# A change to a kernel

A Trainium2 kernel in raw Bass. Each change is traced through the code before it is run; then its result is given, and at the end why.

## The inputs

From the reference program:

~~~python
kernel_name = 'mk_flamingo_gated_d1_seqx_r2_ee2f4d'
~~~

The reference program's inputs, by name, type and shape:

~~~text
x: float32 [2, 2048, 512]
ctx_1024: float32 [2, 77, 512]
g_xattn: float32 [1]
g_ffn: float32 [1]
L0_xattn_Wq: float32 [512, 512]
L0_xattn_bq: float32 [512]
L0_xattn_Wk: float32 [512, 512]
L0_xattn_bk: float32 [512]
L0_xattn_Wv: float32 [512, 512]
L0_xattn_bv: float32 [512]
L0_xattn_Wo: float32 [512, 512]
L0_xattn_bo: float32 [512]
L0_ffn_w1: float32 [2048, 512]
L0_ffn_b1: float32 [2048]
L0_ffn_w2: float32 [512, 2048]
L0_ffn_b2: float32 [512]
~~~

## The kernel

This version passes the check below. Parts that the changes do not touch are left out, as marked.

~~~python
from contextlib import ExitStack
import concourse.bass as bass
from concourse import mybir
F32 = mybir.dt.float32
F32R = mybir.dt.float32r
BF16 = mybir.dt.bfloat16
INT8 = mybir.dt.int8
ALU = mybir.AluOpType
ACT = mybir.ActivationFunctionType
AX = mybir.AxisListType
RMAX = bass.bass_isa.ReduceOp.max
P = 128
D = 512
KD = D // P
HEADS = 16
DK = D // HEADS
B = 2
S = 2048
NK = 77
F = 2048
MF = F // P
CH = 512
TT = CH // P
NT = B * S // P
NC = B * S // CH
# ... lines 26 to 28 left out
MQ = 4
KEPT = 2
# ... lines 31 to 33 left out
MAGIC = 1.5 * 2.0**23
def apart(eng):
    eng.nop(nofuse=True)
class Shared:
    pass
def program(nc, x, ctx_t, wq_t, wk_t, wv_t, wo_t, bq, bk, bv, bo, w1_t, b1, w2_t, b2, g_xattn, g_ffn,
            eye, group_ones, out):
    with ExitStack() as whole:
        def keep(name, shape, dt=F32):
            return whole.enter_context(nc.sbuf_tensor(name, shape, dt))
        def sem(name):
            return whole.enter_context(nc.semaphore(name))
        sh = Shared()
        sh.x1 = keep("x1", [P, NT, D])
        sh.w1_i8 = keep("w1_i8", [P, KD, F], INT8)
        sh.ident = keep("ident", [P, P])
        sh.ident_b = keep("ident_b", [P, P], BF16)
        sh.b1 = keep("b1_sb", [P, MF])
        sh.b2 = keep("b2_sb", [P, D])
        sh.gate = keep("gate", [P, 2])
        sh.mean2 = keep("mean2", [P, NT])
        sh.rstd2 = keep("rstd2", [P, NT])
        sh.amax2 = keep("amax2", [P, NT])
        sh.sw1 = keep("sw1", [P, 1])
        sh.sw2 = keep("sw2", [P, 1])
        sh.hmax = keep("hmax", [P, NC // 2 * MF])
        sh.x1_out = sem("x1_out")
        sh.h_in = [[sem(f"h_in{s}_{q}") for q in range(MF // MQ)] for s in range(2)]
        sh.x1_in = [sem(f"x1_in{s}") for s in range(2)]
        sh.ps = whole.enter_context(nc.psum_tensor("ps", [P, 8, 512], F32))
        sh.x1_dram = nc.dram_tensor("x1_dram", [NC, P, TT, D], F32, kind="Internal").ap()
        sh.h_dram = nc.dram_tensor("h_dram", [NC - KEPT, P, MF, CH], F32, kind="Internal").ap()
        with ExitStack() as attn:
            def sb(name, shape, dt=F32):
                return attn.enter_context(nc.sbuf_tensor(name, shape, dt))
# ... lines 69 to 83 left out
        with ExitStack() as mlp:
            sh.w2_q = mlp.enter_context(nc.sbuf_tensor("w2_q", [P, MF, D], BF16))
            sh.h_sb = mlp.enter_context(nc.sbuf_tensor("h_sb", [P, 2, MF // MQ, MQ, CH], F32))
            sh.xo = mlp.enter_context(nc.sbuf_tensor("xo", [P, 2, TT, D], F32))
            hidden(nc, sem, sh, w2_t)
            output(nc, sem, sh, out)
def attention(nc, sem, sh, x, ctx_t, wq_t, wk_t, wv_t, wo_t, bq, bk, bv, bo, w1_t, b1, b2, g_xattn, g_ffn,
              eye, group_ones):
    ps, x1, prob, v = sh.ps, sh.x1, sh.prob, sh.v
    k_hi, k_lo, wq_hi, wq_lo, wo_hi, wo_lo = sh.k_hi, sh.k_lo, sh.wq_hi, sh.wq_lo, sh.wo_hi, sh.wo_lo
    x_v = x.rearrange("(c t p) d -> c p t d", p=P, t=TT)
    with ExitStack() as own:
        def sb(name, shape, dt=F32):
            return own.enter_context(nc.sbuf_tensor(name, shape, dt))
# ... lines 98 to 136 left out
        v_in = sem("v_in")
# ... lines 138 to 207 left out
        with nc.Block() as block:
            @block.sync
            def _(sp):
# ... lines 211 to 221 left out
                sp.dma_start(wv_raw, slices(wv_t)).then_inc(v_in, 16)
                sp.dma_start(bv_sb[:], row(bv).to_broadcast([P, D])).then_inc(v_in, 16)
                sp.dma_start(sh.ones_g[:], group_ones).then_inc(v_in, 16)
# ... lines 225 to 245 left out
                with sp.Fori(1, NC) as c:
# ... lines 247 to 250 left out
                    sp.dma_start(sh.x1_dram[bass.ds(c, 1), :, :, :].rearrange("o p t d -> p (o t) d"),
                                 x1[:, bass.ds(c * TT, TT), :]).then_inc(x1_out, 16)
                sp.wait_ge(late_in, 32)
            @block.tensor
            def _(pe):
                def transposes(c, t):
                    pe.wait_ge(xn_on, TT * c + t + 1)
                    if not is_step(c, 0) or t:
                        pe.wait_ge(xt_lo_on, TT * c + t)
                    for k in range(KD):
                        mm = nc.tensor.transpose(ps[:, W0, k * P:(k + 1) * P], xn[:, t % 2, k * P:(k + 1) * P],
                                                 sh.ident[:])
                    mm.then_inc(xt_mm, 1)
                def project_q(c, m):
# ... lines 265 to 268 left out
                    for j, (w, r, k) in enumerate(terms):
                        mm = nc.tensor.matmul(ps[:, W0 if m % 2 == 0 else W1, :], w[:, k, m * P:(m + 1) * P],
                                              r[:, k, :], start=(j == 0), stop=(j == len(terms) - 1))
                    mm.then_inc(q_mm, 1)
                def scores_by_token(c, m):
# ... lines 274 to 278 left out
                    for t in range(TT):
                        mm = nc.tensor.matmul(ps[:, t, 0:4 * NK], q_hi[:, m, t * P:(t + 1) * P],
                                              k_hi[:, 4 * m:4 * m + 4, :].rearrange("p h n -> p (h n)"),
                                              start=True, stop=True)
                    mm.then_inc(smax_mm, 1)
                def transpose_max(c):
                    pe.wait_ge(smax_on, KD * c + KD)
                    pe.wait_ge(q_lo_on, KD * c + 3)
                    for t in range(TT):
                        mm = nc.tensor.transpose(ps[0:HEADS, W0, t * P:(t + 1) * P], neg_max[:, t, :], sh.ident[:])
                    mm.then_inc(nmt_mm, 1)
                def scores_by_key(c, p):
                    if p >= 2:
                        pe.wait_ge(exp_on, PAIRS * c + p - 1)
                    if p == 0:
                        pe.wait_ge(q_lo_on, KD * c + KD)
                    for s in range(2):
                        h = 2 * p + s
                        o = ps[0:NK, 2 * (p % 2) + s, :]
                        nc.tensor.matmul(o, k_hi[:, h, :], q_hi[:, h // 4, :], start=True, stop=False)
                        nc.tensor.matmul(o, k_hi[:, h, :], q_lo[:, h // 4, :], start=False, stop=False)
                        nc.tensor.matmul(o, k_lo[:, h, :], q_hi[:, h // 4, :], start=False, stop=False)
                    if p == 0:
                        pe.wait_ge(nmt_on, c + 1)
                    for s in range(2):
                        h = 2 * p + s
                        mm = nc.tensor.matmul(ps[0:NK, 2 * (p % 2) + s, :],
                                              sh.eye16[:, h:h + 1].to_broadcast([HEADS, NK]), neg_max_t[:, :],
                                              start=False, stop=True)
                    mm.then_inc(s_mm, 1)
                def values(c, b, g):
                    pe.wait_ge(exp_on, PAIRS * c + 2 * g + 2)
                    pe.wait_ge(c_on, GROUPS * c + g)
                    for r in range(4):
                        h = 4 * g + r
                        mm = nc.tensor.matmul(ps[DK * r:DK * (r + 1), BC, :], v[:, b, h * DK:(h + 1) * DK],
                                              prob[:, (h // 2) % SLOTS, (h % 2) * CH:(h % 2 + 1) * CH],
                                              start=True, stop=True)
                    mm.then_inc(av_mm, 1)
                def sums(c, g):
                    if g == 0:
                        pe.wait_ge(rsum_on, c)
                    for r in range(4):
                        h = 4 * g + r
                        mm = nc.tensor.matmul(ps[DK * r:DK * (r + 1), BS, :], sh.ones_g[:, g, :],
                                              prob[:, (h // 2) % SLOTS, (h % 2) * CH:(h % 2 + 1) * CH],
                                              start=(g == 0), stop=(g == GROUPS - 1))
                    mm.then_inc(sum_mm, 1)
                def project_out(c, t):
# ... lines 328 to 333 left out
                    for j, (a, w, k) in enumerate(terms):
                        mm = nc.tensor.matmul(ps[:, W1, :], a[:, k, t * P:(t + 1) * P], w[:, k, :],
                                              start=(j == 0), stop=(j == len(terms) - 1))
                    mm.then_inc(o_mm, 1)
                def body(i, b, b_prev, prev, nxt):
                    if nxt is None:
                        values(i - 1, b_prev, GROUPS - 1)
                        sums(i - 1, GROUPS - 1)
                        for k in range(KD):
                            pe.wait_ge(c_lo_on, GROUPS * (i - 1) + k + 1)
                            for t in range(TT):
                                for a, w in ((c_hi, wo_hi), (c_hi, wo_lo), (c_lo, wo_hi)):
                                    mm = nc.tensor.matmul(ps[:, t, :], a[:, k, t * P:(t + 1) * P], w[:, k, :],
                                                          start=(k == 0 and a is c_hi and w is wo_hi),
                                                          stop=(k == KD - 1 and a is c_lo))
                                if k == KD - 1:
                                    mm.then_inc(o_mm, 1)
# ... lines 351 to 353 left out
                    if prev:
                        pe.wait_ge(x1_on, TT * (i - 1))
                    project_q(i, 1)
                    if not prev or b != b_prev:
# ... lines 358 to 363 left out
                    if prev:
                        values(i - 1, b_prev, GROUPS - 1)
                    scores_by_token(i, 3)
                    if prev:
                        sums(i - 1, GROUPS - 1)
                    transpose_max(i)
                    scores_by_key(i, 0)
                    scores_by_key(i, 1)
                    scores_by_key(i, 2)
                    if is_step(i, 0):
                        pe.wait_ge(v_on, B)
                        pe.wait_ge(padded, 2)
                    values(i, b, 0)
                    sums(i, 0)
                    scores_by_key(i, 3)
                    scores_by_key(i, 4)
                    values(i, b, 1)
                    sums(i, 1)
                    if nxt:
                        pe.wait_ge(nmt_on, i + 1)
                        transposes(i + 1, 0)
                    if prev:
                        pe.wait_ge(q_lo_on, KD * i + 4)
                        project_out(i - 1, 0)
                    scores_by_key(i, 5)
                    if nxt:
                        transposes(i + 1, 1)
                    if prev:
                        project_out(i - 1, 1)
                    scores_by_key(i, 6)
                    values(i, b, 2)
                    sums(i, 2)
                    if nxt:
                        transposes(i + 1, 2)
                    if prev:
                        project_out(i - 1, 2)
                    scores_by_key(i, 7)
                    if nxt:
                        transposes(i + 1, 3)
                    if prev:
                        project_out(i - 1, 3)
                pe.wait_ge(ident_in, 16)
                for t in range(TT):
                    transposes(0, t)
                pe.wait_ge(k_in, 48)
                for m in range(GROUPS):
                    for k in range(KD):
                        mm = nc.tensor.matmul(ps[:, m, 0:B * NK], wk_raw[:, k, m * P:(m + 1) * P], ctx_sb[:, k, :],
                                              start=(k == 0), stop=(k == KD - 1))
                    mm.then_inc(k_mm, 1)
                pe.wait_ge(v_in, 48)
                for b in range(B):
                    for k in range(KD):
                        mm = nc.tensor.matmul(ps[0:NK, BC + b, :], ctx_sb[:, k, b * NK:(b + 1) * NK],
                                              wv_raw[:, k, :], start=(k == 0), stop=(k == KD - 1))
                    mm.then_inc(v_mm, 1)
                pe.wait_ge(w_lo_on, 1)
                pe.wait_ge(idents_on, 1)
                body(0, 0, 0, False, True)
                pe.wait_ge(w_lo_on, 2)
                body(1, 0, 0, True, True)
                with pe.Fori(2, NC // B) as i:
                    body(i, 0, 0, True, True)
                body(NC // B, 1, 0, True, True)
                with pe.Fori(NC // B + 1, NC - 1) as i:
                    body(i, 1, 1, True, True)
                body(NC - 1, 1, 1, True, False)
                body(NC, 1, 1, True, None)
            @block.scalar
            def _(act):
                def split_k(b):
                    if b:
                        act.wait_ge(s_mm, PAIRS * (NC // B))
# ... lines 437 to 443 left out
                def xt_high(c, t):
                    act.wait_ge(xt_mm, TT * c + t + 1)
                    nc.scalar.copy(xt_hi[:, :, t * P:(t + 1) * P],
                                   ps[:, W0, :].rearrange("p (k n) -> p k n", k=KD)).then_inc(xt_hi_on, 1)
                def exponentials(c, p):
                    act.wait_ge(s_mm, PAIRS * c + p + 1)
                    act.wait_ge(sum_mm, GROUPS * c + (0 if p < SLOTS else (p - SLOTS) // 2 + 1))
                    nc.scalar.activation(prob[0:NK, p % SLOTS, :].rearrange("p (s n) -> p s n", s=2),
                                         ps[0:NK, 2 * (p % 2):2 * (p % 2) + 2, :], ACT.Exp).then_inc(exp_on, 1)
                def c_copy(c, g, prev):
                    act.wait_ge(av_mm, GROUPS * c + g + 1)
                    if prev:
                        act.wait_ge(c_lo_on, GROUPS * (c - 1) + g + 1)
                    nc.scalar.copy(c_sb[:, g, :], ps[:, BC, :]).then_inc(c_on, 1)
# ... lines 458 to 460 left out
                def round_w1(k):
                    act.wait_ge(w1max_on, KD + 2)
                    nc.scalar.activation(w1_raw[:, k, :], w1_raw[:, k, :], ACT.Copy, bias=MAGIC,
                                         scale=wmax[:, 2:3]).then_inc(w1_rounded, 1)
                def body(i, b, b_prev, prev, nxt):
                    if nxt is None:
# ... lines 467 to 470 left out
                    if prev and b != b_prev:
                        split_k(b)
                    for m in range(KD):
                        act.wait_ge(q_mm, KD * i + m + 1)
                        nc.scalar.activation(q_hi[:, m, :], ps[:, W0 if m % 2 == 0 else W1, :], ACT.Identity,
                                             bias=sh.bq[:, m:m + 1]).then_inc(q_hi_on, 1)
                    if prev:
                        c_copy(i - 1, GROUPS - 1, not is_step(i, 1))
                    act.wait_ge(nmt_mm, i + 1)
                    nc.scalar.copy(neg_max_t[:, :], ps[0:HEADS, W0, :]).then_inc(nmt_on, 1)
                    exponentials(i, 0)
                    exponentials(i, 1)
                    if prev:
                        c_high(i - 1, 0)
                    exponentials(i, 2)
                    if prev:
                        c_high(i - 1, 1)
                    if not prev:
                        act.wait_ge(v_mm, B)
                    c_copy(i, 0, prev)
                    exponentials(i, 3)
                    if prev:
                        c_high(i - 1, 2)
                    exponentials(i, 4)
                    if prev:
                        c_high(i - 1, 3)
                    c_copy(i, 1, prev)
                    if nxt:
                        xt_high(i + 1, 0)
                    if is_step(i, 1):
                        round_w1(0)
                    exponentials(i, 5)
                    if nxt:
                        xt_high(i + 1, 1)
                    if is_step(i, 1):
                        round_w1(1)
                    exponentials(i, 6)
                    c_copy(i, 2, prev)
                    if nxt:
                        xt_high(i + 1, 2)
                    if is_step(i, 1):
                        round_w1(2)
                    exponentials(i, 7)
                    if nxt:
# ... lines 515 to 528 left out
            def _(dve):
                def split_k(b):
                    if b:
                        dve.wait_ge(s_mm, PAIRS * (NC // B))
                    for r in range(4):
# ... lines 534 to 537 left out
                        last = nc.vector.tensor_tensor(lo, sh.k_t[q, :, b * NK:(b + 1) * NK], hi, ALU.subtract)
# ... lines 539 to 543 left out
                def stats1(c, t):
                    if t == 0:
                        dve.wait_ge(x_in, 16 * c + 16)
                        apart(dve)
                    nc.vector.bn_stats(st1[:, t, :], x1[:, tile(c, t), :]).then_inc(ln1_stats, 1)
                    dve.wait_ge(ln1_stats, TT * c + t + 1)
                    apart(dve)
                    nc.vector.bn_aggr(mv1[:, t, :], st1[:, t, :]).then_inc(ln1_aggr, 1)
                def tile(c, t):
                    return c * TT + t if isinstance(c, int) else bass.ds(c * TT + t, 1)
# ... lines 554 to 562 left out
                def xt_low(c, t):
                    dve.wait_ge(xt_hi_on, TT * c + t + 1)
                    cols = slice(t * P, (t + 1) * P)
                    nc.vector.tensor_tensor(xt_lo[:, :, cols], ps[:, W0, :].rearrange("p (k n) -> p k n", k=KD),
                                            xt_hi[:, :, cols].bitcast(F32), ALU.subtract).then_inc(xt_lo_on, 1)
                def q_low(c, m):
                    dve.wait_ge(q_hi_on, KD * c + m + 1)
                    nc.vector.scalar_tensor_tensor(q_lo[:, m, :], ps[:, W0 if m % 2 == 0 else W1, :],
                                                   sh.bq[:, m:m + 1], q_hi[:, m, :].bitcast(F32), ALU.add,
                                                   ALU.subtract).then_inc(q_lo_on, 1)
                def token_max(c, m):
                    dve.wait_ge(smax_mm, KD * c + m + 1)
                    nc.vector.tensor_reduce(neg_max[:, :, 4 * m:4 * m + 4],
                                            ps[:, 0:TT, 0:4 * NK].rearrange("p t (h n) -> p t h n", n=NK),
                                            AX.X, ALU.max, negate=True).then_inc(smax_on, 1)
                def divide(c, g):
# ... lines 579 to 581 left out
                    apart(dve)
# ... lines 583 to 585 left out
                def reciprocals(c):
                    dve.wait_ge(sum_mm, GROUPS * c + GROUPS)
                    dve.wait_ge(cn_on, GROUPS * c)
                    nc.vector.reciprocal(rsum[:], ps[:, BS, :]).then_inc(rsum_on, 1)
                def residual(c, t, bank):
# ... lines 591 to 594 left out
                    nc.vector.scalar_tensor_tensor(xa, ps[:, bank, :], sh.gate[:, 0:1], xa, ALU.mult,
                                                   ALU.add).then_inc(x1_on, 1)
                def stats2(c, t):
                    n_ = TT * c + t
                    xa = flat(x1[:, tile(c, t), :])
                    dve.wait_ge(x1_on, n_ + 1)
                    apart(dve)
                    nc.vector.bn_stats(st2[:], xa).then_inc(ln2_stats, 1)
                    dve.wait_ge(ln2_stats, n_ + 1)
                    if t == 0:
                        dve.wait_ge(ln2_rstd, c)
                    apart(dve)
                    nc.vector.bn_aggr(mv2[:, t, :], st2[:]).then_inc(ln2_aggr, 1)
                    dve.wait_ge(ln2_aggr, n_ + 1)
                    nc.vector.tensor_scalar(cen[:], xa, mv2[:, t, 0:1], None, ALU.subtract).then_inc(ln2_cen, 1)
                    dve.wait_ge(ln2_cen, n_ + 1)
                    am = sh.amax2[:, n_:n_ + 1] if isinstance(n_, int) else sh.amax2[:, bass.ds(n_, 1)]
                    nc.vector.tensor_reduce(am, cen[:], AX.X, ALU.max,
                                            apply_absolute_value=True).then_inc(ln2_amax, 1)
# ... lines 614 to 617 left out
                def body(i, b, b_prev, prev, nxt):
                    first = is_step(i, 0)
                    stats_due = prev and not is_step(i, 1)
                    if nxt is None:
                        stats2(i - 2, 3)
# ... lines 623 to 625 left out
                        for t in range(TT):
                            residual(i - 1, t, t)
                            stats2(i - 1, t)
                        return
                    if prev and b != b_prev:
                        split_k(b)
                    q_low(i, 0)
                    q_low(i, 1)
                    token_max(i, 0)
                    if stats_due:
                        stats2(i - 2, 3)
                    q_low(i, 2)
                    token_max(i, 1)
                    q_low(i, 3)
                    token_max(i, 2)
                    token_max(i, 3)
                    if prev:
                        reciprocals(i - 1)
                        divide(i - 1, 0)
                        divide(i - 1, 1)
                    if nxt:
                        for t in range(TT):
                            stats1(i + 1, t)
                    if prev:
                        divide(i - 1, 2)
                        divide(i - 1, 3)
                    if first:
                        split_w(1, wo_raw, wo_hi, wo_lo)
                        w1_max(0)
                    if nxt:
                        normalize1(i + 1, 0)
                        normalize1(i + 1, 1)
                        xt_low(i + 1, 0)
                        normalize1(i + 1, 2)
                    if first:
                        w1_max(1)
                    if prev:
                        residual(i - 1, 0, W1)
                    if nxt:
                        xt_low(i + 1, 1)
                        normalize1(i + 1, 3)
                    if prev:
                        stats2(i - 1, 0)
                        residual(i - 1, 1, W1)
                    if nxt:
# ... lines 671 to 673 left out
                    if prev:
                        stats2(i - 1, 1)
                        residual(i - 1, 2, W1)
                    if nxt:
# ... lines 678 to 687 left out
                    if prev:
                        stats2(i - 1, 2)
# ... lines 690 to 703 left out
                for m in range(GROUPS):
                    dve.wait_ge(k_mm, m + 1)
                    nc.vector.tensor_scalar(sh.k_t[:, m, :], ps[:, m, 0:B * NK], bk_sb[:, m:m + 1], float(DK) ** -0.5,
# ... lines 707 to 714 left out
                dve.wait_ge(v_in, 48)
                for b in range(B):
                    dve.wait_ge(v_mm, b + 1)
                    nc.vector.tensor_tensor(v[0:NK, b, :], ps[0:NK, BC + b, :], bv_sb[0:NK, :], ALU.add
# ... lines 719 to 721 left out
            def _(pool):
# ... lines 723 to 727 left out
                def rstd_1(c):
                    pool.wait_ge(ln1_aggr, TT * c + TT)
                    apart(pool)
                    nc.gpsimd.tensor_scalar(ve1[:], mv1[:, :, 1], EPS, 1.0, ALU.add, ALU.mult).then_inc(ln1_ve, 1)
                    pool.wait_ge(ln1_ve, c + 1)
                    nc.gpsimd.tensor_tensor(rstd1[:], ve1[:], minus_half[:], ALU.pow).then_inc(ln1_rstd, 1)
                def cols(c):
                    return slice(c * TT, (c + 1) * TT) if isinstance(c, int) else bass.ds(c * TT, TT)
# ... lines 736 to 741 left out
                def c_low(c, g):
                    pool.wait_ge(c_hi_on, GROUPS * c + g + 1)
                    nc.gpsimd.tensor_tensor(c_lo[:, g, :], c_sb[:, g, :], c_hi[:, g, :].bitcast(F32),
                                            ALU.subtract).then_inc(c_lo_on, 1)
                def add_bias(c, t):
                    pool.wait_ge(xn_on, TT * c + t + 1)
                    if isinstance(c, int):
                        xa = x1[:, c * TT + t, :]
                    else:
                        xa = x1[:, bass.ds(c * TT + t, 1), :].rearrange("p o d -> p (o d)")
                    nc.gpsimd.tensor_tensor(xa, xa, sh.bo_gate[:], ALU.add).then_inc(xg_on, 1)
                def body(i, b, b_prev, prev, nxt):
                    if prev and not is_step(i, 1):
                        rstd_2(i - 2)
                    if prev:
                        c_low(i - 1, 0)
                        c_low(i - 1, 1)
                    if nxt:
                        rstd_1(i + 1)
                    if prev:
                        c_low(i - 1, 2)
                        c_low(i - 1, 3)
                    if nxt:
                        for t in range(TT):
                            add_bias(i + 1, t)
                    if is_step(i, 0):
                        pool.wait_ge(w1max_on, KD + 1)
                        nc.gpsimd.partition_all_reduce(wmax[:, 1:2], wmax[:, 0:1], P, RMAX).then_inc(w1max_all, 1)
                    if is_step(i, 1):
                        for k in range(KD):
# ... lines 772 to 774 left out
                            nc.gpsimd.tensor_scalar(sh.w1_i8[:, k, :], w1_raw[:, k, :], -MAGIC, 1.0, ALU.add,
                                                    ALU.mult).then_inc(w1_narrow, 1)
                    if nxt is None:
                        rstd_2(i - 1)
                rstd_1(0)
# ... lines 780 to 783 left out
def hidden(nc, sem, sh, w2_t):
    ps, x1, hmax, x1_out = sh.ps, sh.x1, sh.hmax, sh.x1_out
    NJ = NC // 2
    PT = 2 * TT
    RING = 4
    YS = 4
# ... lines 790 to 792 left out
    h_kept = x1[:, :, :].rearrange("p t d -> p (t d)").rearrange("p (m n) -> p m n", m=MF)
    with ExitStack() as own:
        def sb(name, shape, dt=F32):
            return own.enter_context(nc.sbuf_tensor(name, shape, dt))
        xq_t = sh.h_sb[:, 1].rearrange("p q m n -> p (q m n)").bitcast(BF16).rearrange(
            "p (c k n) -> p c k n", c=NC, k=KD)
        w1_q = sb("w1_q", [P, KD, F], BF16)
        w2_raw = sh.h_sb[:, 0].rearrange("p q m n -> p (q m) n")
        h_ring = sh.xo[:, :, :, :].rearrange("p s t d -> p (s t d)").rearrange("p (r n) -> p r n", r=RING)
        y = sb("y", [P, YS, D])
        xq = sb("xq", [P, YS, D], BF16)
        w2m = sb("w2m", [P, MF])
# ... lines 805 to 807 left out
        b1s = sb("b1s", [P, MF])
# ... lines 809 to 826 left out
        def one(j):
            return j if isinstance(j, int) else bass.ds(j, 1)
        with nc.Block() as block:
            @block.sync
            def _(sp):
                sp.dma_start(w2_raw[:, :, :], w2_t.rearrange("(m p) d -> p m d", p=P)).then_inc(w2_in, 16)
                with sp.Fori(0, NJ - KEPT // 2) as j:
                    for m in range(MF):
                        sp.wait_ge(h_on, MF * j + m + 1)
                        apart(sp)
                        sp.dma_start(sh.h_dram[bass.ds(2 * j, 2), :, m, :].rearrange("s p n -> p s n"),
                                     h_ring[:, m % RING, :].rearrange("p (s n) -> p s n", s=2)
                                     ).then_inc(h_out[m % RING], 16)
                sp.wait_ge(x1_out, 16 * NC)
                for s in range(RING):
                    sp.wait_ge(h_out[s], 16 * (NJ - KEPT // 2) * (MF // RING))
                sp.wait_ge(hmax_on, MF * (NJ - 1))
                for s in range(2):
                    sp.dma_start(sh.xo[:, s, :, :], sh.x1_dram[NC - KEPT + s]).then_inc(sh.x1_in[s], 16)
                sp.wait_ge(h_mm, MF * (NJ - 1))
                for q in range(NJ - 1):
                    sp.dma_start(sh.h_sb[:, 1, q, :, :], sh.h_dram[1][:, q * MQ:(q + 1) * MQ, :]
                                 ).then_inc(sh.h_in[1][q], 16)
                for q in range(MF // MQ):
                    sp.wait_ge(w2_done, q + 1)
                    sp.dma_start(sh.h_sb[:, 0, q, :, :], sh.h_dram[0][:, q * MQ:(q + 1) * MQ, :]
                                 ).then_inc(sh.h_in[0][q], 16)
            @block.tensor
            def _(pe):
                def transposes(n, u):
                    pe.wait_ge(xq_on, n + 1)
                    if not isinstance(n, int) or n >= 2:
                        pe.wait_ge(xqt_on, n - 1)
                    bank = ps[:, T0 if u % 2 == 0 else T1, 0:256].bitcast(BF16)
                    for k in range(KD):
                        mm = nc.tensor.transpose(bank[:, k * P:(k + 1) * P], xq[:, u % YS, k * P:(k + 1) * P],
                                                 sh.ident_b[:])
                    mm.then_inc(xqt_mm, 1)
                def step(j, first, last):
                    pe.wait_ge(xqt_on, PT * j + PT)
                    for m in range(MF):
                        if first:
                            pe.wait_ge(w1_wide, m + 1)
                        if not first or m >= 2:
                            pe.wait_ge(h_on, MF * j + m - 1)
                        for k in range(KD):
                            for s in range(2):
                                mm = nc.tensor.matmul(ps[:, 2 * (m % 2) + s, :], w1_q[:, k, m * P:(m + 1) * P],
                                                      xq_t[:, one(2 * j + s), k, :], start=(k == 0),
                                                      stop=(k == KD - 1))
                        mm.then_inc(h_mm, 1)
                        if m in T_AT and not last:
                            transposes(PT * (j + 1) + T_AT.index(m), T_AT.index(m))
                for u in range(PT):
                    transposes(u, u)
                step(0, True, False)
                with pe.Fori(1, NJ - 1) as j:
                    step(j, False, False)
                step(NJ - 1, False, True)
            @block.scalar
            def _(act):
                def transposed(j, u):
                    act.wait_ge(xqt_mm, PT * j + u + 1)
                    dst = xq_t[:, one(2 * j + u // TT), :, (u % TT) * P:(u % TT + 1) * P]
                    if not isinstance(j, int):
                        dst = dst.rearrange("p o k n -> p (o k) n")
                    bank = ps[:, T0 if u % 2 == 0 else T1, 0:256].bitcast(BF16)
                    nc.scalar.copy(dst, bank.rearrange("p (k n) -> p k n", k=KD)).then_inc(xqt_on, 1)
                def step(j, last):
                    is_first = isinstance(j, int) and j == 0
                    for m in range(MF):
                        act.wait_ge(h_mm, MF * j + m + 1)
                        if last:
                            dst = h_kept[:, m, :]
                            if m == 0:
                                act.wait_ge(y_on, NT)
                        else:
                            dst = h_ring[:, m % RING, :]
                            act.wait_ge(h_out[m % RING], 16 * ((MF // RING) * j + m // RING))
                            if not isinstance(j, int) or m >= RING:
                                act.wait_ge(hmax_on, MF * j + m + 1 - RING)
                        nc.scalar.activation(dst.rearrange("p (s n) -> p s n", s=2),
                                             ps[:, 2 * (m % 2):2 * (m % 2) + 2, :], ACT.Gelu,
                                             bias=b1s[:, m:m + 1], scale=sc[:, 4:5]).then_inc(h_on, 1)
                        if is_first and MQ + PT + m < MF:
                            widen(MQ + PT + m)
                        if m in T_AT and not last:
                            transposed(j + 1, T_AT.index(m))
# ... lines 915 to 917 left out
                for m in range(MQ):
                    widen(m)
                for u in range(PT):
                    widen(MQ + u)
                    transposed(0, u)
                act.wait_ge(xs_on, 5)
                step(0, False)
                with act.Fori(1, NJ - 1) as j:
                    step(j, False)
                step(NJ - 1, True)
            @block.vector
            def _(dve):
# ... lines 930 to 942 left out
                def normalized(n, u):
                    if not isinstance(n, int) or n >= YS:
# ... lines 945 to 947 left out
                    if not isinstance(n, int):
                        xa = xa.rearrange("p o d -> p (o d)")
                    col = slice(n, n + 1) if isinstance(n, int) else i
                    nc.vector.tensor_scalar(y[:, u % YS, :], xa, sh.mean2[:, col], rs2[:, col], ALU.subtract,
                                            ALU.mult).then_inc(y_on, 1)
                def round_tile(n, u):
                    dve.wait_ge(y_on, n + 1)
                    if not isinstance(n, int) or n >= YS:
                        dve.wait_ge(xqt_mm, n - YS + 1)
                    apart(dve)
                    nc.vector.tensor_scalar(xq[:, u % YS, :], y[:, u % YS, :], MAGIC, -MAGIC, ALU.add,
                                            ALU.add).then_inc(xq_on, 1)
                def step(j, last):
                    for m in range(MF):
                        if m in Q_AT and not last:
                            u = Q_AT.index(m)
                            normalized(PT * (j + 1) + u, u)
                            round_tile(PT * (j + 1) + u, u)
                        dve.wait_ge(h_on, MF * j + m + 1)
                        src = h_kept[:, m, :] if last else h_ring[:, m % RING, :]
                        n = MF * j + m
                        dst = hmax[:, n:n + 1] if isinstance(n, int) else hmax[:, bass.ds(n, 1)]
                        nc.vector.tensor_reduce(dst, src, AX.X, ALU.max, apply_absolute_value=True).then_inc(hmax_on, 1)
                        if m in W2_AT and not last and not isinstance(j, int):
                            k = bass.ds((j - 1) * (MF // 2) + W2_AT.index(m), 1)
                            nc.vector.tensor_reduce(w2m[:, k], w2_raw[:, k, :], AX.X, ALU.max,
                                                    apply_absolute_value=True).then_inc(w2max_on, 1)
# ... lines 975 to 979 left out
                step(0, False)
                dve.wait_ge(w2_in, 16)
                with dve.Fori(1, NJ - 1) as j:
                    step(j, False)
                dve.wait_ge(w2max_on, MF)
# ... lines 985 to 988 left out
                dve.wait_ge(w2max_on, MF + 2)
                nc.vector.reciprocal(sc[:, 7:8], sh.sw2[:]).then_inc(w2max_on, 1)
                step(NJ - 1, True)
            @block.gpsimd
            def _(pool):
                pool.wait_ge(xmax_on, 2)
                nc.gpsimd.partition_all_reduce(sc[:, 1:2], sc[:, 0:1], P, RMAX).then_inc(xmax_all, 1)
                pool.wait_ge(w2max_on, MF + 1)
                nc.gpsimd.partition_all_reduce(sc[:, 6:7], sc[:, 5:6], P, RMAX).then_inc(w2max_all, 1)
                pool.wait_ge(w2max_on, MF + 3)
                for q in range(4):
                    w = w2_raw[:, 4 * q:4 * q + 4, :]
                    nc.gpsimd.tensor_scalar(w, w, sc[:, 7:8], MAGIC, ALU.mult, ALU.add).then_inc(w2_rounded, 1)
                    pool.wait_ge(w2_rounded, q + 1)
                    nc.gpsimd.tensor_scalar(sh.w2_q[:, 4 * q:4 * q + 4, :], w, -MAGIC, 1.0, ALU.add, ALU.mult
                                            ).then_inc(w2_done, 1)
def output(nc, sem, sh, out):
    ps, w2_q, h_sb, xo, h_in, x1_in = sh.ps, sh.w2_q, sh.h_sb, sh.xo, sh.h_in, sh.x1_in
    out_v = out.rearrange("(c t p) d -> c p t d", p=P, t=TT)
    NJ = NC // 2
    NQ = MF // MQ
    h_kept = sh.x1[:, :, :].rearrange("p t d -> p (t d)").rearrange("p (m s n) -> p m s n", m=MF, s=2)
    with ExitStack() as own:
        def sb(name, shape, dt=F32):
            return own.enter_context(nc.sbuf_tensor(name, shape, dt))
        h_q = sb("h_q", [P, 2, MF, CH], BF16)
# ... lines 1015 to 1018 left out
        h_rnd = sem("h_rnd")
        hq_on = sem("hq_on")
        xb_on = sem("xb_on")
        y_mm = sem("y_mm")
# ... lines 1023 to 1065 stand in the diff
            def _(pe):
                def step(j, s):
                    u = 2 * j + s
                    for t in range(TT):
                        if not isinstance(j, int):
                            pe.wait_ge(out_on, TT * u + t - 7)
                        for m in range(MF):
                            if t == 0 and m % MQ == 0:
                                pe.wait_ge(hq_on, NQ * u + m // MQ + 1)
# ... lines 1075 to 1102 stand in the diff
                dve.wait_ge(hmax_all, 1)
                nc.vector.tensor_scalar(hs[:, 2:3], hs[:, 1:2], MIN_RANGE, 1.0 / QP, ALU.max,
                                        ALU.mult).then_inc(hs_on, 1)
                dve.wait_ge(hs_on, 2)
                nc.vector.reciprocal(hs[:, 3:4], hs[:, 2:3]).then_inc(hs_on, 1)
# ... lines 1108 to 1119 stand in the diff
                    for t in range(TT):
                        n = TT * (2 * j + s) + t
                        dve.wait_ge(y_mm, n + 1)
# ... lines 1123 to 1142 stand in the diff
                nc.gpsimd.partition_all_reduce(hs[:, 1:2], hs[:, 0:1], P, RMAX).then_inc(hmax_all, 1)
                pool.wait_ge(hs_on, 5)
                with pool.Fori(0, NJ) as j:
                    for s in range(2):
                        pool.wait_ge(x1_in[s], 16 * j + 16)
                        for t in range(TT):
                            nc.gpsimd.tensor_tensor(xo[:, s, t, :], xo[:, s, t, :], b2s[:], ALU.add
# ... lines 1150 to 1152 left out
def kernel(x, ctx_1024, g_xattn, g_ffn, L0_xattn_Wq, L0_xattn_bq, L0_xattn_Wk, L0_xattn_bk, L0_xattn_Wv,
# ... lines 1154 to 1179 left out
    return r.results[0]["out_0"].reshape(B, S, D)
~~~

## The check

Each version is built for the chip and then run in the instruction-level simulator with its race detector on. The run must end, and the outputs must be finite and agree with the reference within bounds. A version can fail by a data race, a semaphore race, a deadlock, NaN or inf, wrong values, a read of memory that it has not written, or a refusal by the build. The simulator fills memory that was never written with NaN and refuses most reads of bytes that still belong to an earlier tile.

## Change 1, to the kernel above

~~~diff
--- before.py
+++ after.py
@@ -1023,43 +1023,39 @@
         out_on = sem("out_on")
         out_done = [sem(f"out_done{s}") for s in range(2)]
         def at(a, j, s):
-            if isinstance(j, int):
-                return a[s + (2 * (j - 1) if j else NC - KEPT)]
-            return a[bass.ds(2 * j + (s - 2), 1)].rearrange("o p t d -> p (o t) d")
+            return a[s + (2 * (j - 1) if j else NC - KEPT)]
+        def h_piece(j, s, q):
+            return h_sb[:, s, q, :, :] if j % 2 else h_kept[:, q * MQ:(q + 1) * MQ, s, :]
         with nc.Block() as block:
             @block.sync
             def _(sp):
-                def load_h(j, s):
-                    for q in range(NQ):
-                        if not isinstance(j, int) or j > 1:
-                            sp.wait_ge(hq_on, NQ * (2 * j + s - 2) + q + 1)
-                            apart(sp)
-                        sp.dma_start(h_sb[:, s, q, :, :], at(sh.h_dram, j, s)[:, q * MQ:(q + 1) * MQ, :]
+                def load_h(j, s, qs=range(NQ)):
+                    for q in qs:
+                        if j >= 2:
+                            sp.wait_ge(hq_on, NQ * (2 * (j - 2) + s) + q + 1)
+                        sp.dma_start(h_piece(j, s, q), at(sh.h_dram, j, s)[:, q * MQ:(q + 1) * MQ, :]
                                      ).then_inc(h_in[s][q], 16)
                 def load_x1(j, s):
                     sp.wait_ge(out_done[s], 16 * j)
-                    apart(sp)
                     sp.dma_start(xo[:, s, :, :], at(sh.x1_dram, j, s)).then_inc(x1_in[s], 16)
                 def store(j, s):
                     sp.wait_ge(out_on, TT * (2 * j + s) + TT)
-                    apart(sp)
                     sp.dma_start(at(out_v, j, s), xo[:, s, :, :]).then_inc(out_done[s], 16)
-                sp.dma_start(h_sb[:, 1, NQ - 1, :, :], at(sh.h_dram, 1, 1)[:, (NQ - 1) * MQ:NQ * MQ, :]
-                             ).then_inc(h_in[1][NQ - 1], 16)
-                for s in range(2):
-                    load_h(2, s)
-                    store(0, s)
-                    load_x1(1, s)
-                with sp.Fori(2, NJ - 1) as j:
+                load_h(1, 1, range(NQ - 1, NQ))
+                load_h(2, 0)
+                load_h(2, 1, range(0, 2))
+                store(0, 0)
+                load_x1(1, 0)
+                load_h(2, 1, range(2, NQ))
+                load_h(3, 0)
+                store(0, 1)
+                load_x1(1, 1)
+                load_h(3, 1)
+                for j in range(1, NJ):
                     for s in range(2):
-                        load_h(j + 1, s)
-                        store(j - 1, s)
-                        load_x1(j, s)
-                for s in range(2):
-                    store(NJ - 2, s)
-                    load_x1(NJ - 1, s)
-                for s in range(2):
-                    store(NJ - 1, s)
+                        store(j, s)
+                        if j < NJ - 1:
+                            load_x1(j + 1, s)
                 sp.wait_ge(out_done[0], 16 * NJ)
                 sp.wait_ge(out_done[1], 16 * NJ)
             @block.tensor
@@ -1075,28 +1071,27 @@
                             mm = nc.tensor.matmul(ps[:, 4 * s + t, :], h_q[:, s, m, t * P:(t + 1) * P], w2_q[:, m, :],
                                                   start=(m == 0), stop=(m == MF - 1))
                         mm.then_inc(y_mm, 1)
-                step(0, 0)
+                for q in range(NQ):
+                    pe.wait_ge(hq_on, q + 1)
+                    for t in range(TT):
+                        for m in range(q * MQ, (q + 1) * MQ):
+                            mm = nc.tensor.matmul(ps[:, t, :], h_q[:, 0, m, t * P:(t + 1) * P], w2_q[:, m, :],
+                                                  start=(m == 0), stop=(m == MF - 1))
+                        if q == NQ - 1:
+                            mm.then_inc(y_mm, 1)
                 step(0, 1)
                 with pe.Fori(1, NJ) as j:
                     step(j, 0)
                     step(j, 1)
             @block.scalar
             def _(act):
-                def step(j, s):
-                    u = 2 * j + s
-                    if not isinstance(j, int):
-                        act.wait_ge(y_mm, TT * u - TT)
+                for u in range(NC):
+                    if u >= 2:
+                        act.wait_ge(y_mm, TT * (u - 1))
                     for q in range(NQ):
                         act.wait_ge(h_rnd, NQ * u + q + 1)
-                        src = (h_kept[:, q * MQ:(q + 1) * MQ, s, :] if isinstance(j, int)
-                               else h_sb[:, s, q, :, :])
-                        nc.scalar.activation(h_q[:, s, q * MQ:(q + 1) * MQ, :], src, ACT.Copy,
-                                             bias=-MAGIC).then_inc(hq_on, 1)
-                step(0, 0)
-                step(0, 1)
-                with act.Fori(1, NJ) as j:
-                    step(j, 0)
-                    step(j, 1)
+                        nc.scalar.activation(h_q[:, u % 2, q * MQ:(q + 1) * MQ, :], h_piece(u // 2, u % 2, q),
+                                             ACT.Copy, bias=-MAGIC).then_inc(hq_on, 1)
             @block.vector
             def _(dve):
                 nc.vector.tensor_reduce(hs[:, 0:1], sh.hmax[:], AX.X, ALU.max).then_inc(hs_on, 1)
@@ -1108,12 +1103,10 @@
                 nc.vector.scalar_tensor_tensor(hs[:, 4:5], hs[:, 2:3], sh.sw2[:, 0:1], sh.gate[:, 1:2], ALU.mult,
                                                ALU.mult).then_inc(hs_on, 1)
                 dve.wait_ge(hs_on, 4)
-                def rounded(j, s, kept):
+                def rounded(j, s):
                     for q in range(NQ):
-                        if kept:
-                            src = h_kept[:, q * MQ:(q + 1) * MQ, s, :]
-                        else:
-                            src = h_sb[:, s, q, :, :]
+                        src = h_piece(j, s, q)
+                        if j:
                             dve.wait_ge(h_in[s][q], 16 * j)
                         nc.vector.tensor_scalar(src, src, hs[:, 3:4], MAGIC, ALU.mult, ALU.add).then_inc(h_rnd, 1)
                 def results(j, s):
@@ -1123,20 +1116,13 @@
                         dve.wait_ge(xb_on, n + 1)
                         nc.vector.scalar_tensor_tensor(xo[:, s, t, :], ps[:, 4 * s + t, :], hs[:, 4:5],
                                                        xo[:, s, t, :], ALU.mult, ALU.add).then_inc(out_on, 1)
-                rounded(0, 0, True)
+                rounded(0, 0)
                 nc.vector.tensor_scalar(b2s[:], sh.b2[:], hs[:, 4:5], None, ALU.mult).then_inc(hs_on, 1)
-                rounded(0, 1, True)
-                results(0, 0)
-                rounded(1, 0, False)
-                results(0, 1)
-                with dve.Fori(1, NJ - 1) as j:
-                    rounded(j, 1, False)
-                    results(j, 0)
-                    rounded(j + 1, 0, False)
-                    results(j, 1)
-                rounded(NJ - 1, 1, False)
-                results(NJ - 1, 0)
-                results(NJ - 1, 1)
+                rounded(0, 1)
+                for u in range(NC):
+                    if u < NC - 2:
+                        rounded(u // 2 + 1, u % 2)
+                    results(u // 2, u % 2)
             @block.gpsimd
             def _(pool):
                 pool.wait_ge(hs_on, 1)
~~~

### Trace

1. The diff, hunk by hunk. Constants: NC=8, KEPT=2, NJ=4, NQ=4, MQ=4, TT=4, MF=16.
 - `at`: static indices only (h_dram, x1_dram, out_v).
 - `h_piece`: new. Odd j uses `h_sb[:, s, q]`, even j uses `h_kept[:, 4q:4q+4, s, :]` (the bytes of `x1`).
 - SP: `load_h` now gates on `hq_on` of the unit two j earlier; `apart(sp)` is gone; the order of loads and stores is rewritten and unrolled.
 - PE: unit 0 is looped q, then t, then m on banks 0 to 3.
 - ACT: unrolled over u, gated by `y_mm`, reading `h_piece`.
 - DVE: `rounded` works on `h_piece`, waits `h_in[s][q]` for j>0; rounding and results are unrolled over u.

2. Indices. `at(sh.h_dram, j, s)` gives chunk s+2(j-1): j=1 gives 0,1; j=2 gives 2,3; j=3 gives 4,5. That fits the 6 chunks of h_dram. `at(out_v, 0, s)` and `at(sh.x1_dram, 0, s)` use 6+s, agreeing with hidden's `x1_dram[NC - KEPT + s]`. Closed.

3. Shapes. `h_kept` is 16*2*512 = 16384 fp32 per partition, the same as `x1` at 32*512. A piece is [P,4,512] in either store, and the DRAM slice `[:, q*MQ:(q+1)*MQ, :]` is [P,4,512]. The DMA's partition comes from dim 0 alone. Legal.

4. PE unit 0. For q=0..3 it waits `hq_on` q+1, then for each t issues four matmuls into `ps[:, t, :]`. Does interleaving four open groups break accumulation? Each t owns a separate bank, `start` is at m==0 only, `stop` at m==15. The Trainium skill's PSUM page makes the clearing per bank, so group t=1 cannot clear group t=0. At q=3 there are four `y_mm` increments, in order t=0..3, so DVE's `y_mm` n+1 still means bank t. Closed.

5. ACT reuse of `h_q`. u=2 waits `y_mm` 4, u=3 waits 8, u=7 waits 24. Each means unit u-2 has finished on PE. Since `h_q[:, u % 2]` was last used by u-2, the overwrite is ordered.

6. DVE order: rounded(0,0), b2s, rounded(0,1), then u=0: rounded(1,0), results(0,0); u=1: rounded(1,1), results(0,1); u=2: rounded(2,0), results(1,0); u=5: rounded(3,1), results(2,1); u=6 and u=7: results only. `h_rnd` therefore counts units 0..7 in order, as ACT waits `NQ * u + q + 1`.

7. Can SP's order deadlock? load_h(2,0) needs `hq_on` 1..4; load_h(2,1,0..1) needs 5,6; store(0,0) needs `out_on` 4. Those need units 0,1 rounded, plus rounded(1,0), whose h_in loads were issued in hidden. The q=3 piece of (1,1) is SP's first DMA. load_h(3,0) needs `hq_on` 9..12, i.e. unit 2 after `y_mm` 4, which depends on nothing later on SP. load_h(3,1) needs 13..16, i.e. unit 3 after `y_mm` 8. load_x1(1,0) comes before load_h(3,0), so results(1,0) can get its residual. Stores for j=1..3 follow in u order. No cycle.

8. Data overwrite of pieces. load_h(2,0) q writes h_kept after `hq_on` q+1, which follows ACT's read of h_piece(0,0,q), itself after DVE's in-place write. load_h(3,s) q waits `NQ*(2+s)+q+1`, the ACT read of h_piece(1,s,q). WAR is ordered on both buffers. x1's outgoing DMAs were awaited in hidden with `sp.wait_ge(x1_out, 16 * NC)`.

9. Now the completion semaphore of those loads. `h_in[s][q]` is one per (s,q), while each (s,q) now has two buffers. Increments on `h_in[0][0]`: hidden's DMA of `h_dram[0]` (to 16), load_h(2,0) q=0 (to 32), load_h(3,0) q=0 (to 48). Can two be in flight at once?
 - In the old code load_h(2,0) q=0 waited `hq_on` ≥ 4*(4+0-2)+1 = 9. That is unit 2's first copy, which follows DVE's `wait_ge(h_in[0][0], 16)`. One load was in flight per semaphore.
 - In the new code it waits `hq_on` ≥ 4*(0)+0+1 = 1: unit 0's first copy, made from kept data. `rounded(0, 0)` has `if j:` false and waits on no `h_in`.
 - Does anything before SP's issue wait for hidden's DMA? In hidden, SP issues the h_sb[:, 0, q] loads as its last printed instructions, with no wait on `h_in`. In output the first wait on `h_in[0][0]` is in rounded(1,0), on DVE, after rounded(0,1). Lines 1015 to 1018 and the end of a Block are not shown to await DMA completions; the printed waits do not.

10. Consequence. DVE's `dve.wait_ge(h_in[0][0], 16)` can be met by the increments of either DMA. The DMA page of the Trainium skill says completion is not FIFO per issuing engine, and that two DMAs in flight on one semaphore can pass a wait for the earlier with the later's increments. Both being on SP's queue gives no order. Mixed counts could release DVE on h_sb[:, 0, 0] before its own load has landed.

11. Is it confined to the first trip? At `h_in[0][0]` ≥ 32 (rounded(2,0)), load_h(3,0) q=0 may already be issued: it waits `hq_on` 9, from unit 2, rounded after the wait for 16 only. On SP it also stands behind load_x1(1,0)'s wait for `out_done[0]` 16. So the 48-increment is unordered with the wait for 32, but store(0,0) was queued behind load_h(2,0) and is awaited before it, so a second fault is not shown here. The same holds for s=1. For `h_in[1][3]`, SP's own first DMA and load_h(2,1) q=3 (gate `hq_on` 8, unit 1) are both before any wait on `h_in[1][3]`.

12. Other semaphores for contrast. load_x1(j,s) waits `out_done[s]` 16*j; that store waited `out_on`, which followed Pool's wait on `x1_in[s]`. One in flight, ordered. `out_done[s]`: store(j,s) needs results(j,s), which needs load_x1(j,s), which waited the prior store. Ordered.

13. Removed `apart(sp)`: each wait now directly precedes a static DMA. The Trainium skill does not say what such a nop buys; nothing printed makes it decide.

14. Weighing. Buffers, banks, counts and progress hold. The fault is `h_in[s][q]` shared by two outstanding loads, a structural lack of order present on every schedule, though stale data would appear only on some. A race detector should report the wait at 16 or the second increment as a semaphore race; the resulting read/write race on h_sb is its secondary form. Residual doubt: an unseen wait between blocks for hidden's loads would cure the first trip. Forecast: the version fails with a semaphore race on `h_in`.

Verdict before the run: it fails with a semaphore race (chance of passing: 14 in 100).

### Result

The version failed with a semaphore race.

~~~text
SemaphoreRace: SP (I-5787) increments semaphore 101:h_in0_0 from 16 to 32 and is not ordered after DVE (I-6268)'s wait for it >= 16, which can be met by SP (I-4077) (incremented it to 16) and also by this update: on hardware the wait may pass after either.
~~~

## Trying a fix

Steps 9 and 10 found it: SP I-4077 is the load of `h_dram[0]` that brings `h_in0_0` to 16, I-5787 is `load_h(2, 0)` at `q` 0, and DVE I-6268 waits in `rounded(1, 0)`. The patch gives each buffer's loads their own semaphore, for all `s` and `q`.

~~~diff
--- before.py
+++ after.py
@@ -1027,4 +1027,7 @@
         def h_piece(j, s, q):
             return h_sb[:, s, q, :, :] if j % 2 else h_kept[:, q * MQ:(q + 1) * MQ, s, :]
+        h_even_in = [[sem(f"h_even_in{s}_{q}") for q in range(NQ)] for s in range(2)]
+        def h_sem(j, s, q):
+            return h_in[s][q] if j % 2 else h_even_in[s][q]
         with nc.Block() as block:
             @block.sync
@@ -1035,5 +1038,5 @@
                             sp.wait_ge(hq_on, NQ * (2 * (j - 2) + s) + q + 1)
                         sp.dma_start(h_piece(j, s, q), at(sh.h_dram, j, s)[:, q * MQ:(q + 1) * MQ, :]
-                                     ).then_inc(h_in[s][q], 16)
+                                     ).then_inc(h_sem(j, s, q), 16)
                 def load_x1(j, s):
                     sp.wait_ge(out_done[s], 16 * j)
@@ -1108,5 +1111,5 @@
                         src = h_piece(j, s, q)
                         if j:
-                            dve.wait_ge(h_in[s][q], 16 * j)
+                            dve.wait_ge(h_sem(j, s, q), 16 * ((j + 1) // 2))
                         nc.vector.tensor_scalar(src, src, hs[:, 3:4], MAGIC, ALU.mult, ALU.add).then_inc(h_rnd, 1)
                 def results(j, s):
~~~

Loads for `j` 1 and 3 keep `h_in` at 16 and 32; the load for `j` 2 raises its own semaphore to 16. `load_h(3, s)` waits for `hq_on` of the `j` 1 piece, which follows DVE's wait for 16, so its increment is ordered. Eight more semaphores must fit, which the printed names make likely. A memory race that the first message hid is the other risk; the buffer chains traced argue against it. Chance of passing: 90 in 100.

The patched version passed the check.

The run confirms the cause and the forecast: the patched version passed, with no second fault behind the first. It was not run on a chip. The patch cures the fault and adds no order: the gates, the early loads into `h_kept` and the order of stores stay as the change set them. It costs eight semaphores, whose fit was called likely because not every line is printed, and the build accepted them. The three hunks were tested only together.

## Why change 1 failed

The message names an update that can also meet a wait and is not ordered after it. Such an update is safe if it is ordered after the wait, or after the increments that the wait counted; here it was ordered after neither. Before the change the gate of 9 gave that order, since unit 2's first copy follows DVE's wait for 16.

A chip could be harmed too: the DMA page of the Trainium skill says two DMAs in flight on one semaphore can pass a wait before the first has landed, so DVE may round stale bytes (not run).

The trace in hindsight. The forecast of the trace was right. Step 9 decided it: gate 9 before, gate 1 now, on a semaphore shared by two buffers.

Step 11 has one false phrase: for `h_in[1][3]` the two loads "are both before any wait". `load_h(2, 1)` at q=3 also stands behind `store(0, 0)`, which waits for `out_on` 4, and DVE may pass its wait for 16 before that load issues. That load and the wait are unordered, but the two loads are not: SP issues the second after its wait for `out_done[0]` 16, whose store is queued behind the first.

Step 9 left open a wait for these loads between blocks, on left-out lines. The message settles it: had I-4077's load been awaited before I-5787, the update would have been ordered after the increment that the wait counted, and safe. The patched version does not share the semaphore: loads for even j use another semaphore.

To carry over. When a change adds a second buffer and lets its load start earlier, check each completion semaphore that the two buffers share: unless the consumer's wait counts the new load too, the new load's gate must follow the consumer's wait on that same semaphore, or the completion of the loads which that wait counts, not merely the release of the buffer. Otherwise give each buffer its own semaphore.
